# A change to a kernel

A Trainium2 kernel in Tile for eight cores. Each change is traced through the code before it is run; then its result is given, and at the end why.

## The inputs

From the reference program:

~~~python
kernel_name = 'mk_flamingo_gated_d1_seqx_r8_667950'
~~~

The reference program's inputs, by name, type and shape, before any split over the cores:

~~~text
x: bfloat16 [4, 256, 256]
ctx_512: bfloat16 [4, 256, 64]
g_xattn: bfloat16 [1]
g_ffn: bfloat16 [1]
L0_xattn_W_k: bfloat16 [64, 64]
L0_xattn_b_k: bfloat16 [64]
L0_xattn_ln_gamma: bfloat16 [256]
L0_xattn_ln_beta: bfloat16 [256]
L0_ffn_gate_w: bfloat16 [256, 8]
L0_ffn_gate_b: bfloat16 [8]
L0_ffn_w1: bfloat16 [8, 256, 1024]
L0_ffn_b1: bfloat16 [8, 1024]
L0_ffn_w2: bfloat16 [8, 1024, 256]
L0_ffn_b2: bfloat16 [8, 256]
~~~

## The kernel

This version passes the check below.

~~~python
from contextlib import ExitStack
import ml_dtypes
import numpy as np
from concourse import bass, mybir
from concourse.kernels.custom_comms.operand import get_peer_info
from concourse.libnrt import PhysicalAddress
from concourse.libnrt_rust import logical_to_physical_core_id
F32 = mybir.dt.float32
BF16 = mybir.dt.bfloat16
ACT = mybir.ActivationFunctionType
ALU = mybir.AluOpType
AX = mybir.AxisListType
ENG = mybir.EngineType
NB, S, D, F, E = 4, 256, 256, 1024, 8
LE = 4
NS = LE - 1
CAP = 100
P = 128
CA = 160
def input_shard_spec():
    return {
        "x": (("core_a", "core_b"), None, None),
        "ctx_512": (("core_a", "core_b"), None, None),
        "L0_ffn_w1": ("hbm", None, None),
        "L0_ffn_b1": ("hbm", None),
        "L0_ffn_w2": ("hbm", None, None),
        "L0_ffn_b2": ("hbm", None),
    }
def to_rank0(arm):
    rank0 = logical_to_physical_core_id(arm.logical - arm.logical % 8, arm.node_id_4)
    return get_peer_info(arm.pa, PhysicalAddress.from_phys(rank0, node_id=arm.node_id_4))
def kernel(tc, ins, outs):
    nc = tc.nc
    ins = {k: h[tuple(slice(None) for _ in h.shape)] for k, h in ins.items()}
    x_d, ctx_d = ins["x"], ins["ctx_512"]
    out = outs[0][:, :, :]
    v, a, g, pe, sp = nc.vector, nc.scalar, nc.gpsimd, nc.tensor, nc.sync
    ident_d = nc.inline_tensor(np.eye(P, dtype=ml_dtypes.bfloat16), name="ident_const")
    route_d = nc.inline_tensor(np.concatenate(
        [np.triu(np.ones((P, P))), np.tile(np.arange(1, S + 1), (P, 1))], axis=1).astype(ml_dtypes.bfloat16), name="route_const")
    with (
        tc.sbuf_pool(name="const", bufs=1) as cp,
        tc.sbuf_pool(name="work", bufs=2) as wp,
        tc.psum_pool(name="ps", bufs=7) as psa,
        tc.psum_pool(name="pw", bufs=1) as psw,
        tc.manual_schedule(engines={ENG.PE, ENG.Activation, ENG.DVE, ENG.SP, ENG.Pool}),
        ExitStack() as stack,
    ):
        x_sb = cp.tile([P, 2, D], BF16, name="x_sb")
        ctx_sb = cp.tile([P, 2, 64], BF16, name="ctx_sb")
        wk_sb = cp.tile([P, 64], BF16, name="wk_sb")
        ident = cp.tile([P, P], BF16, name="ident")
        gam = cp.tile([64, 256], BF16, name="gam")
        bet = cp.tile([P, 256], BF16, name="bet")
        gg = cp.tile([P, 2], BF16, name="gg")
        b1r = cp.tile([32, P], BF16, name="b1r")
        b2 = cp.tile([P, LE, D], BF16, name="b2")
        gw = cp.tile([P, 2, E], BF16, name="gw")
        gb = cp.tile([P, E], BF16, name="gb")
        route = cp.tile([P, P + S], BF16, name="route")
        tri, iota = route[:, 0:P], route[:, P:P + S]
        w1 = [cp.tile([P, 2, F], BF16, name=f"w1_{e}") for e in range(LE)]
        w2 = [cp.tile([P, 8, D], BF16, name=f"w2_{e}") for e in range(LE)]
        sp.dma_start(out=ctx_sb[:], in_=ctx_d[0].rearrange("(t p) d -> p t d", p=P))
        sp.dma_start(out=ident[:], in_=ident_d[:, :])
        sp.dma_start(out=x_sb[:, 0, :], in_=x_d[0, 0:P, :])
        sp.dma_start(out=x_sb[:, 1, :], in_=x_d[0, P:S, :])
        sp.dma_start(out=gg[:, 0:1], in_=ins["g_xattn"].unsqueeze(0).broadcast_to([P, 1]))
        sp.dma_start(out=bet[:], in_=ins["L0_xattn_ln_beta"].unsqueeze(0).broadcast_to([P, 256]))
        sp.dma_start(out=gw[:], in_=ins["L0_ffn_gate_w"].rearrange("(k p) e -> p k e", p=P))
        def load_w1(e):
            sp.dma_start(out=w1[e][:], in_=ins["L0_ffn_w1"][e].rearrange("(k p) f -> p k f", p=P))
        def load_w2(e, c0=0, c1=8):
            sp.dma_start(out=w2[e][:, c0:c1, :], in_=ins["L0_ffn_w2"][e, c0 * P:c1 * P, :].rearrange("(c p) d -> p c d", p=P))
        load_w1(0)
        sp.dma_start(out=b1r[:], in_=ins["L0_ffn_b1"].rearrange("e (c p) -> (e c) p", p=P))
        sp.dma_start(out=gb[:], in_=ins["L0_ffn_gate_b"].unsqueeze(0).broadcast_to([P, E]))
        sp.dma_start(out=route[:], in_=route_d[:, :])
        load_w2(0)
        for e in range(1, LE):
            load_w1(e)
        for e in range(1, LE):
            if e == LE - 1:
                load_w2(e, 0, 4)
                load_w2(e, 4, 8)
            else:
                load_w2(e)
            if e == 1:
                sp.dma_start(out=b2[:], in_=ins["L0_ffn_b2"].unsqueeze(0).broadcast_to([P, LE, D]))
        g.dma_start(out=wk_sb[0:64, :], in_=ins["L0_xattn_W_k"])
        g.dma_start(out=gam[:], in_=ins["L0_xattn_ln_gamma"].unsqueeze(0).broadcast_to([64, 256]))
        g.dma_start(out=gg[:, 1:2], in_=ins["g_ffn"].unsqueeze(0).broadcast_to([P, 1]))
        near, far = range(1, 4), range(4, 8)
        pieces = [(far, 0, 0, P), (near, 0, 0, D), (far, 0, P, D - P),
                  (near, 1, 0, CA), (far, 1, 0, CA), (near, 1, CA, D - CA), (far, 1, CA, D - CA)]
        every = [cp.tile([P, len(ranks), n], BF16, name=f"every{i}") for i, (ranks, t, c0, n) in enumerate(pieces)]
        fin = [cp.tile([P, 4, D], BF16, name=f"fin{t}") for t in range(2)]
        a.preload_act_table_set("natural_log_exp_and_others")
        negj = cp.tile([P, 256], BF16, name="negj")
        v.memset(negj[:], -1.0 / 256)
        ones = cp.tile([P, P], BF16, name="ones")
        v.memset(ones[:], 1.0)
        cT, gram, tt, ttg, oT0, oT1 = (cp.tile([P, n], BF16, name=name) for name, n in (
            ("cT", 256), ("gram", 64), ("tt", 256), ("ttg", 256), ("oT0", P), ("oT1", P)))
        oT = [oT0, oT1]
        for x in (wk_sb, gram, cT, oT0, tt, ttg, oT1):
            v.memset(x[64:P, :], 0.0)
        first_e = (v.partition_id() % 2) * LE
        pid = nc.partition_id([ENG.Activation, ENG.DVE, ENG.SP])
        warm_ps = psw.tile([P, 2, 256], F32, name="warm_ps", tag="w")
        def warm(n, m=2):
            for _ in range(n):
                pe.matmul(warm_ps[:, 0:m, :], negj[:, 0:P], negj[:].unsqueeze(1).broadcast_to([P, m, 256]), start=True, stop=True)
        warm(4)
        m_ps = psa.tile([64, 1], F32, name="m_ps", tag="a")
        for k in range(2):
            pe.matmul(m_ps[:], ctx_sb[:, k, :], negj[:, 0:1], start=k == 0, stop=k == 1)
        ctxm_ps = psa.tile([P, 64], F32, name="ctxm_ps", tag="a")
        for k in range(2):
            pe.matmul(ctxm_ps[:], negj[:, 0:P], ctx_sb[:, k, :], start=k == 0, stop=k == 1)
        cT_ps = psa.tile([64, 256], F32, name="cT_ps", tag="a")
        for k in range(2):
            pe.matmul(cT_ps[:, k * P:(k + 1) * P], ctx_sb[:, k, :], ident[:], start=True, stop=True)
        g_ps = psa.tile([64, 64], F32, name="g_ps", tag="a")
        pe.matmul(g_ps[:], wk_sb[:], wk_sb[:], start=True, stop=True)
        mneg = cp.tile([64, 1], F32, name="mneg")
        v.tensor_copy(mneg[:], m_ps[:])
        ctxc = cp.tile([P, 2, 64], BF16, name="ctxc")
        v.tensor_tensor(ctxc[:], ctx_sb[:], ctxm_ps[:].unsqueeze(1).broadcast_to([P, 2, 64]), ALU.add)
        a.activation(cT[0:64, :], cT_ps[:], ACT.Identity, bias=mneg[:])
        v.tensor_copy(gram[0:64, :], g_ps[:])
        xT_ps, xT, o_ps, z_ps, zg_ps = [], [], [], [], []
        for t in range(2):
            xT_ps.append(psa.tile([P, 2, P], BF16, name=f"xT_ps{t}", tag="a"))
            xT.append(cp.tile([P, 2, P], BF16, name=f"xT{t}"))
        mv = cp.tile([P, 2, 2], F32, name="mv")
        st = cp.tile([P, 2, 6], F32, name="st")
        epx = cp.tile([P, 2], F32, name="epx")
        def x_transposes(t):
            for jt in range(2):
                pe.transpose(xT_ps[t][:, jt, :], x_sb[:, t, jt * P:(jt + 1) * P], ident[:])
        def eps_keys(t):
            v.bn_aggr(mv[:, t, :], st[:, t, :])
            v.tensor_scalar(epx[:, t:t + 1], mv[:, t, 1:2], 1e-5, 256e-6, ALU.add, ALU.mult)
        def o_mm(t):
            o_ps.append(psa.tile([64, P], F32, name=f"o_ps{t}", tag="a"))
            for jt in range(2):
                pe.matmul(o_ps[t][:], ctxc[:, jt, :], xT[t][:, jt, :], start=jt == 0, stop=jt == 1)
        def z_mm(t):
            z_ps.append(psa.tile([P, 256], F32, name=f"z_ps{t}", tag="a"))
            pe.matmul(z_ps[t][:], oT[t][:], tt[:], start=True, stop=True)
        def zg_mm(t):
            zg_ps.append(psa.tile([P, 256], F32, name=f"zg_ps{t}", tag="a"))
            pe.matmul(zg_ps[t][:], oT[t][:], ttg[:], start=True, stop=True)
        t_ps = [psa.tile([64, 256], F32, name=f"t_ps{i}", tag="a") for i in range(2)]
        tg = cp.tile([P, 2], F32, name="tg")
        tg0 = cp.tile([P, 2], F32, name="tg0")
        hf = cp.tile([P, 1], F32, name="hf")
        tgn = cp.tile([P, 1], F32, name="tgn")
        nm1 = cp.tile([P, 2], F32, name="nm1")
        hm1 = cp.tile([P, 2], F32, name="hm1")
        x_transposes(0)
        v.tensor_copy(xT[0][:], xT_ps[0][:])
        x_transposes(1)
        a.copy(xT[1][:], xT_ps[1][:])
        pe.matmul(t_ps[0][:], gram[:], cT[:], start=True, stop=True)
        v.bn_stats(st[:, 0, :], x_sb[:, 0, :])
        a.copy(tt[0:64, :], t_ps[0][:])
        o_mm(0)
        v.tensor_copy(oT[0][0:64, :], o_ps[0][:])
        pe.matmul(t_ps[1][:], gram[:], cT[:], start=True, stop=True)
        o_mm(1)
        z_mm(0)
        v.tensor_tensor(ttg[0:64, :], t_ps[1][:], gam[:], ALU.mult)
        a.copy(oT[1][0:64, :], o_ps[1][:])
        a.activation(tg0[:], gg[:], ACT.Exp, scale=2.0)
        eps_keys(0)
        zg_mm(0)
        z_mm(1)
        zg_mm(1)
        v.bn_stats(st[:, 1, :], x_sb[:, 1, :])
        g.tensor_scalar(tg0[:], tg0[:], 1.0, None, ALU.add)
        v.reciprocal(tg0[:], tg0[:])
        eps_keys(1)
        l_ps = psa.tile([P, 5, E], F32, name="l_ps", tag="a")
        for t in range(2):
            for k in range(2):
                pe.matmul(l_ps[:, t, :], xT[t][:, k, :], gw[:, k, :], start=k == 0, stop=k == 1)
        for k in range(2):
            pe.matmul(l_ps[:, 4, :], ones[:], gw[:, k, :], start=k == 0, stop=k == 1)
        warm(1)
        b1_ps = psa.tile([P, 32], BF16, name="b1_ps", tag="a")
        pe.transpose(b1_ps[:], b1r[:], ident[:32, :32])
        b1 = cp.tile([P, 32], F32, name="b1")
        def col(name):
            return [cp.tile([P, 1], F32, name=f"{name}{t}") for t in range(2)]
        def wide(name, dt=F32):
            return [cp.tile([P, 256], dt, name=f"{name}{t}") for t in range(2)]
        sz, rs, nmx, sm, s1, r1 = (col(n) for n in ("sz", "rs", "nmx", "sm", "s1", "r1"))
        u, ex, xc, x1c, xh, h = wide("u"), wide("ex", BF16), wide("xc"), wide("x1c", BF16), wide("xh"), wide("h", BF16)
        junk = cp.tile([P, 256], F32, name="junk")
        junkv = cp.tile([P, 256], F32, name="junkv")
        xe = col("xe")
        xx = cp.tile([P, 2], F32, name="xx")
        tgs = cp.tile([P, 1], F32, name="tgs")
        def key_norm(t):
            a.activation(junk[:], z_ps[t][:], ACT.Square, accum_out=sz[t][:])
            a.activation(rs[t][:], sz[t][:], ACT.Ln, scale=1.0 / 256, bias=epx[:, t:t + 1])
            a.activation(rs[t][:], rs[t][:], ACT.Exp, scale=-0.5)
        def logits(t):
            v.scalar_tensor_tensor(u[t][:], zg_ps[t][:], rs[t][:], bet[:], ALU.mult, ALU.add)
            if t == 0:
                v.tensor_scalar(tgs[:], tgn[:], tgn[:], 1e-5, ALU.mult, ALU.add)
            else:
                v.tensor_scalar(xx[:], mv[:, :, 1], tgs[:], None, ALU.add)
            v.tensor_reduce(nmx[t][:], u[t][:], AX.X, ALU.max, negate=True)
        def softmax_exp(t):
            a.activation(ex[t][:], u[t][:], ACT.Exp, bias=nmx[t][:], accum_out=sm[t][:])
        dg = cp.tile([P, P], BF16, name="dg")
        def residual(t):
            v.scalar_tensor_tensor(x1c[t][:], ex[t][:], sm[t][:], xc[t][:], ALU.mult, ALU.add)
        def mean_squares(t):
            a.activation(junk[:], ex[t][:], ACT.Square, scale=1.0 / 16, accum_out=s1[t][:])
        def sum_reciprocal(t):
            v.reciprocal(sm[t][:], sm[t][:])
        def cross(t):
            v.scalar_tensor_tensor(junkv[:], ex[t][:], 2.0 / 256, xc[t][:], ALU.mult, ALU.mult, accum_out=xe[t][:])
        def factor(t):
            v.tensor_scalar(sm[t][:], sm[t][:], tg[:, 0:1], None, ALU.mult)
        def moment(t):
            v.tensor_scalar(s1[t][:], s1[t][:], sm[t][:], xe[t][:], ALU.mult, ALU.add)
        def norm2(t):
            a.activation(r1[t][:], s1[t][:], ACT.Ln, scale=sm[t][:], bias=xx[:, t:t + 1])
            a.activation(r1[t][:], r1[t][:], ACT.Exp, scale=-0.5)
        g.tensor_scalar(tg[:], tg0[:], -2.0, 1.0, ALU.mult, ALU.add)
        g.tensor_scalar(tgn[:], tg[:, 0:1], 1.0 / 256, None, ALU.mult)
        g.tensor_scalar(nm1[:], mv[:, :, 0], tgn[:], -1.0, ALU.add, ALU.mult)
        g.tensor_scalar(xc[0][:], x_sb[:, 0, :], nm1[:, 0:1], None, ALU.add)
        g.tensor_scalar(xc[1][:], x_sb[:, 1, :], nm1[:, 1:2], None, ALU.add)
        g.tensor_scalar(hf[:], tg[:, 1:2], 0.5, None, ALU.mult)
        g.tensor_scalar(hm1[:], nm1[:], -0.5, None, ALU.mult)
        for e in every[:2]:
            g.memset(e[:], 0.0)
        key_norm(0)
        logits(0)
        key_norm(1)
        lx = cp.tile([P, 2, E], F32, name="lx")
        a.copy(lx[:], l_ps[:, 0:2, :])
        softmax_exp(0)
        a.copy(b1[:], b1_ps[:])
        logits(1)
        mean_squares(0)
        sum_reciprocal(0)
        cross(0)
        factor(0)
        softmax_exp(1)
        mean_squares(1)
        moment(0)
        norm2(0)
        sum_reciprocal(1)
        cross(1)
        factor(1)
        residual(0)
        exT, exT_ps = [], []
        for t in range(2):
            exT.append(cp.tile([P, 2, P], BF16, name=f"exT{t}"))
            exT_ps.append(psa.tile([P, 2, P], BF16, name=f"exT_ps{t}", tag="a"))
        def ex_transposes(t):
            for k in range(2):
                pe.transpose(exT_ps[t][:, k, :], ex[t][:, k * P:(k + 1) * P], ident[:])
            a.copy(exT[t][:], exT_ps[t][:])
        def ex_logits(t):
            for k in range(2):
                pe.matmul(l_ps[:, 2 + t, :], exT[t][:, k, :], gw[:, k, :], start=k == 0, stop=k == 1)
        ex_transposes(0)
        warm(2)
        ex_transposes(1)
        warm(2)
        warm(1, 1)
        hT = cp.tile([P, 2, S], BF16, name="hT")
        def h_transposes(t):
            if t == 0:
                for k, copy in enumerate((v.tensor_copy, a.copy)):
                    hT_ps = psa.tile([P, P], F32, name="hT_ps0", tag="a")
                    pe.matmul(hT_ps[:], x1c[0][:, k * P:(k + 1) * P], dg[:], start=True, stop=True)
                    copy(hT[:, k, 0:P], hT_ps[:])
                for i in range(2):
                    ex_logits(i)
                warm(1)
            else:
                hT_ps = psa.tile([P, 2, P], BF16, name="hT_ps1", tag="a")
                for k in range(2):
                    pe.transpose(hT_ps[:, k, :], h[t][:, k * P:(k + 1) * P], ident[:])
                v.tensor_copy(hT[:, :, P:S], hT_ps[:])
        acc, b2c = wide("acc"), wide("b2c")
        y = wide("y", BF16)
        hid = [cp.tile([P, 8, S], BF16, name=f"hid{e}") for e in range(1)]
        def up_mm(ph, e, ft, t0, n):
            for k in range(2):
                pe.matmul(ph, w1[e][:, k, ft * P:(ft + 1) * P], hT[:, k, t0:t0 + n], start=k == 0, stop=k == 1)
        def down_mm(po, t, fts, c0=0, n=D):
            for ft in fts:
                pe.matmul(po[:], hid[0][:, ft, t * P:(t + 1) * P], w2[0][:, ft, c0:c0 + n], start=ft == 0, stop=ft == 7)
        v.tensor_scalar(dg[:], ident[:], r1[0][:], None, ALU.mult)
        moment(1)
        residual(1)
        a.activation(r1[1][:], s1[1][:], ACT.Ln, scale=sm[1][:], bias=xx[:, 1:2])
        h_transposes(0)
        a.activation(r1[1][:], r1[1][:], ACT.Exp, scale=-0.5)
        a.preload_act_table_set("gelu_apprx_tanh_and_others")
        for e in every[2:]:
            g.memset(e[:], 0.0)
        cc = stack.enter_context(tc.collective(
            replica_groups=[list(range(8))], shared_outs=[e[:] for e in every], sems=len(pieces)))
        lg = cp.tile([P, 2, E], F32, name="lg")
        for t in range(2):
            v.scalar_tensor_tensor(lg[:, t, :], l_ps[:, 4, :], nm1[:, t:t + 1], lx[:, t, :], ALU.mult, ALU.add)
        v.tensor_scalar(h[1][:], x1c[1][:], r1[1][:], None, ALU.mult)
        for t in range(2):
            v.scalar_tensor_tensor(lg[:, t, :], l_ps[:, 2 + t, :], sm[t][:], lg[:, t, :], ALU.mult, ALU.add)
        for t in range(2):
            v.scalar_tensor_tensor(lg[:, t, :], lg[:, t, :], r1[t][:], gb[:], ALU.mult, ALU.add)
        ph0 = [[psa.tile([P, 4, P], F32, name="ph", tag="a"), psa.tile([P, 4, P], F32, name="ph", tag="a")],
               [psa.tile([P, 4, P], F32, name="ph", tag="a"), psw.tile([P, 4, P], F32, name="ph", tag="w")]]
        def up0(t, ft):
            up_mm(ph0[t][ft // 4][:, ft % 4, :], 0, ft, t * P, P)
        def gelu0(t, ft):
            a.activation(hid[0][:, ft, t * P:(t + 1) * P], ph0[t][ft // 4][:, ft % 4, :], ACT.Gelu_apprx_tanh, bias=b1[:, ft:ft + 1])
        for ft in range(8):
            up0(0, ft)
            if ft == 1:
                h_transposes(1)
                v.tensor_scalar(h[0][:], x1c[0][:], r1[0][:], None, ALU.mult)
        for ft in range(4):
            up0(1, ft)
        for t in range(2):
            g.tensor_scalar(xh[t][:], x1c[t][:], 0.5, hm1[:, t:t + 1], ALU.mult, ALU.add)
        mx = cp.tile([P, 2, 8], F32, name="mx")
        hs = cp.tile([P, 2], F32, name="hs")
        th = cp.tile([P, 2, E], F32, name="th")
        ge = cp.tile([P, 2, E], F32, name="ge")
        comb = cp.tile([P, 2, E], F32, name="comb")
        cl = cp.tile([P, 2, LE], F32, name="cl")
        for t in range(2):
            v.max(mx[:, t, :], lg[:, t, :])
        sel = cp.tile([P, 2, NS], BF16, name="sel")
        routed = cp.tile([P, 2, NS], F32, name="routed")
        place = cp.tile([P, 2, NS], F32, name="place")
        count = cp.tile([1, 1], mybir.dt.int32, name="count")
        v.tensor_tensor(sel[:], lg[:, :, bass.ds(first_e + 1, NS)], mx[:, :, 1:2].broadcast_to([P, 2, NS]), ALU.is_ge)
        v.tensor_tensor(hs[:], mx[:, :, 0], mx[:, :, 1], ALU.add)
        v.tensor_copy(routed[:], sel[:])
        v.scalar_tensor_tensor(th[:], hs[:].unsqueeze(2).broadcast_to([P, 2, E]), -0.5, lg[:], ALU.mult, ALU.add)
        v.tensor_tensor(ge[:], lg[:], mx[:, :, 1:2].broadcast_to([P, 2, E]), ALU.is_ge)
        for ft in range(5):
            gelu0(0, ft)
        a.activation(th[:], th[:], ACT.Tanh)
        for ft in range(5, 8):
            gelu0(0, ft)
        place_ps = psa.tile([P, 3, NS], F32, name="place_ps", tag="a")
        pe.matmul(place_ps[:, 0, :], tri, sel[:, 0, :], start=True, stop=True)
        pe.matmul(place_ps[:, 1, :], ones[:], sel[:, 0, :], start=True, stop=False)
        pe.matmul(place_ps[:, 1, :], tri, sel[:, 1, :], start=False, stop=True)
        pe.matmul(place_ps[:, 2, :], ones[:], sel[:, 0, :], start=True, stop=False)
        pe.matmul(place_ps[:, 2, :], ones[:], sel[:, 1, :], start=False, stop=True)
        for ft in range(4, 8):
            up0(1, ft)
        for ft in range(3):
            gelu0(1, ft)
        class Round:
            def __init__(self, first, n):
                self.n, self.late = n, first > 0
                self.copy = a.copy if self.late else v.tensor_copy
                self.iota = iota[:, first:first + n]
                self.parts = [(c, min(CAP, n - c)) for c in range(0, n, CAP)]
                np_ = len(self.parts)
                self.hot = cp.tile([P, NS, 2, n], BF16, name=f"hot{first}")
                self.hotw = cp.tile([P, NS, 2, n], BF16, name=f"hotw{first}")
                self.back = cp.tile([CAP, np_, NS, 2, P], BF16, name=f"back{first}")
                self.hd = cp.tile([P, NS, 2, n], BF16, name=f"hd{first}")
                self.hid = cp.tile([P, NS, 8, n], BF16, name=f"hid_{first}")
                self.y = cp.tile([CAP, np_, NS, D], BF16, name=f"y_{first}")
            def psum(self, shape, dt, name):
                return psw.tile(shape, dt, name=name, tag="w") if self.late else psa.tile(shape, dt, name=name, tag="a")
            def slots(self, j):
                for t in range(2):
                    (g if self.late else v).tensor_scalar(self.hot[:, j, t, :], self.iota, (place if self.late else place_ps)[:, t, j:j + 1],
                                    routed[:, t, j:j + 1], ALU.is_equal, ALU.mult)
            def dispatch(self, j):
                ps = self.psum([P, 2, self.n], F32, "hd_ps")
                for k in range(2):
                    for t in range(2):
                        pe.matmul(ps[:, k, :], h[t][:, k * P:(k + 1) * P], self.hot[:, j, t, :], start=t == 0, stop=t == 1)
                return ps
            def dispatched(self, j, ps):
                self.copy(self.hd[:, j, :, :], ps[:])
            def up(self, j):
                per = 512 // self.n
                cuts = [0, 1, 3, 8] if j == 0 and per >= 5 else [*range(0, 8, per), 8]
                for fts in map(range, cuts, cuts[1:]):
                    f0 = fts[0]
                    ph = self.psum([P, per, self.n], F32, "ph")
                    for ft in fts:
                        for k in range(2):
                            pe.matmul(ph[:, ft - f0, :], w1[1 + j][:, k, ft * P:(ft + 1) * P], self.hd[:, j, k, :],
                                      start=k == 0, stop=k == 1)
                    b = (1 + j) * 8 + f0
                    if not self.late and j == NS - 1:
                        n = len(fts)
                        v.tensor_tensor(ph[:, 0:n, :], ph[:, 0:n, :], b1[:, b:b + n].unsqueeze(2).broadcast_to([P, n, self.n]), ALU.add)
                        a.activation(self.hid[:, j, fts[0]:fts[-1] + 1, :], ph[:, 0:n, :], ACT.Gelu_apprx_tanh)
                        continue
                    for ft in fts:
                        b = (1 + j) * 8 + ft
                        a.activation(self.hid[:, j, ft, :], ph[:, ft - f0, :], ACT.Gelu_apprx_tanh, bias=b1[:, b:b + 1])
            def weights(self, j):
                for t in range(2):
                    (g if self.late else v).tensor_scalar(self.hotw[:, j, t, :], self.iota, place[:, t, j:j + 1],
                                    cl[:, t, 1 + j:2 + j], ALU.is_equal, ALU.mult)
            def transposes(self):
                for i, (c, m) in enumerate(self.parts):
                    ps = self.psum([m, NS, 2, P], BF16, "back_ps")
                    for j in range(NS):
                        for t in range(2):
                            pe.transpose(ps[:, j, t, :], self.hotw[:, j, t, c:c + m], ident[:])
                    self.copy(self.back[0:m, i, :, :, :], ps[:])
            def down_ps(self, w=D):
                return [self.psum([m, w], F32, "po") for c, m in self.parts]
            def down_mm(self, po, j, fts, c0=0, w=D):
                for (c, m), ps in zip(self.parts, po):
                    for ft in fts:
                        pe.matmul(ps[:], self.hid[:, j, ft, c:c + m], w2[1 + j][:, ft, c0:c0 + w], start=ft == 0, stop=ft == 7)
            def down_bias(self, po, j, c0=0, w=D):
                for i, ((c, m), ps) in enumerate(zip(self.parts, po)):
                    v.tensor_tensor(self.y[0:m, i, j, c0:c0 + w], ps[:], b2[0:m, 1 + j, c0:c0 + w], ALU.add)
            def down(self, j, c0=0, w=D):
                po = self.down_ps(w)
                self.down_mm(po, j, range(8), c0, w)
                self.down_bias(po, j, c0, w)
            def down_t(self, j):
                ps = self.psum([P, 2, self.n], F32, "po")
                for k in range(2):
                    for ft in range(8):
                        pe.matmul(ps[:, k, :], w2[1 + j][:, ft, k * P:(k + 1) * P], self.hid[:, j, ft, :], start=ft == 0, stop=ft == 7)
                yT = cp.tile([P, 2, self.n], BF16, name=f"yT{j}")
                v.tensor_copy(yT[:], ps[:])
                return yT
            def down_back(self, j, yT):
                ps = self.psum([self.n, 2, P], BF16, "po")
                for k in range(2):
                    pe.transpose(ps[:, k, :], yT[:, k, :], ident[:])
                v.tensor_tensor(self.y[0:self.n, 0, j, :], ps[:].rearrange("p k d -> p (k d)"), b2[0:self.n, 1 + j, :], ALU.add)
            def down_late(self, j):
                for i, (c, m) in enumerate(self.parts):
                    ps = self.psum([m, D], F32, "po")
                    for ft in range(8):
                        pe.matmul(ps[:], self.hid[:, j, ft, c:c + m], w2[1 + j][:, ft, :], start=ft == 0, stop=ft == 7)
                    a.copy(junk[0:m, :], ps[:])
                    g.tensor_tensor(self.y[0:m, i, j, :], junk[0:m, :], b2[0:m, 1 + j, :], ALU.add)
            def combine(self, into, js):
                t, c0, n, ps = into
                terms = [(i, m, j) for j in js for i, (c, m) in enumerate(self.parts)]
                for i, m, j in terms:
                    pe.matmul(ps[:], self.back[0:m, i, j, t, :], self.y[0:m, i, j, c0:c0 + n],
                              start=j == 0 and i == 0, stop=j == NS - 1 and i == len(self.parts) - 1)
        later = Round(CAP, S - CAP)
        first = Round(0, CAP)
        po0 = psa.tile([P, D], F32, name="po", tag="a")
        down_mm(po0, 0, range(2))
        first.slots(0)
        first.slots(1)
        ps = [first.dispatch(0)]
        down_mm(po0, 0, range(2, 4))
        ps.append(first.dispatch(1))
        down_mm(po0, 0, range(4, 6))
        first.dispatched(0, ps[0])
        v.tensor_scalar(th[:], th[:], 1.0, hf[:], ALU.add, ALU.mult)
        first.slots(2)
        v.tensor_tensor(comb[:], th[:], ge[:], ALU.mult)
        first.dispatched(1, ps[1])
        v.tensor_copy(cl[:], comb[:, :, bass.ds(first_e, LE)])
        v.tensor_copy(place[:], place_ps[:, 0:2, :])
        v.tensor_reduce(count[:], place_ps[0:1, 2, :], AX.X, ALU.max)
        first.up(0)
        down_mm(po0, 0, range(6, 8))
        ps.append(first.dispatch(2))
        v.tensor_scalar(acc[0][:], po0[:], cl[:, 0, 0:1], None, ALU.mult)
        first.dispatched(2, ps[2])
        for t in range(2):
            g.tensor_scalar(b2c[t][:], b2[:, 0, :], cl[:, t, 0:1], None, ALU.mult)
            g.tensor_tensor(xh[t][:], xh[t][:], b2c[t][:], ALU.add)
            if t == 0:
                g.tensor_tensor(acc[t][:], acc[t][:], xh[t][:], ALU.add)
        first.weights(0)
        for j in range(1, NS):
            if j == NS - 1:
                first.weights(j)
            first.up(j)
            if j < NS - 1:
                first.weights(j)
        for ft in range(3, 8):
            gelu0(1, ft)
        yT0 = first.down_t(0)
        first.transposes()
        yT1 = first.down_t(1)
        first.down_back(0, yT0)
        for c0 in (0, P):
            first.down(2, c0, P)
            if c0 == 0:
                first.down_back(1, yT1)
        def sum_ps(n):
            return psa.tile([P, n], F32, name="po", tag="a")
        sums = [(0, 0, P, sum_ps(P)), (0, P, P, sum_ps(P)), (1, 0, D, sum_ps(D))]
        def finish(t, c0, n, ps):
            dst, src = (y, acc) if t == 0 else (acc, xh)
            v.tensor_tensor(dst[t][:, c0:c0 + n], src[t][:, c0:c0 + n], ps[:], ALU.add)
        first.combine(sums[0], range(NS))
        finish(*sums[0])
        first.combine(sums[1], range(2))
        first.combine(sums[2], range(2))
        first.combine(sums[1], [2])
        finish(*sums[1])
        first.combine(sums[2], [2])
        finish(*sums[2])
        for c0, n in ((0, CA), (CA, D - CA)):
            po = sum_ps(n)
            down_mm(po, 1, range(8), c0, n)
            v.scalar_tensor_tensor(y[1][:, c0:c0 + n], po[:], cl[:, 1, 0:1], acc[1][:, c0:c0 + n], ALU.mult, ALU.add)
        most = nc.values_load(count[:], engines=[ENG.PE, ENG.Activation, ENG.Pool],
                              skip_runtime_bounds_check_because="the count is only compared")
        with tc.If(most > CAP):
            for j in range(NS):
                later.slots(j)
                later.dispatched(j, later.dispatch(j))
                later.weights(j)
            later.transposes()
            for j in range(NS):
                later.up(j)
                later.down_late(j)
            for t in range(2):
                ps = later.psum([P, D], F32, "po")
                later.combine((t, 0, D, ps), range(NS))
                a.copy(junk[:], ps[:])
                g.tensor_tensor(y[t][:], y[t][:], junk[:], ALU.add)
        for arm in tc.SwitchCoreId([ENG.Pool], n=256):
            rank = arm.logical % 8
            if rank == 0:
                cc.wait_entry_barrier(synchronizes=[e[:] for e in every])
                chip = [type(arm)(k, n=256) for k in range(256)]
                chip = [p for p in chip if p.node_id_4 == arm.node_id_4 and 0 <= p.logical - arm.logical < 8]
                for i, (ranks, t, c0, n) in enumerate(pieces):
                    peers = [p for p in chip if p.logical - arm.logical in ranks]
                    cc.wait_inc(cc.sems[i], sum(to_rank0(p).peer_dma_mask.bit_count() for p in peers), acquire=[every[i][:]])
            else:
                to = to_rank0(arm)
                for i, (ranks, t, c0, n) in enumerate(pieces):
                    if rank in ranks:
                        cc.remote_dma(every[i][:, rank - ranks[0], :], y[t][:, c0:c0 + n], remote_sem=cc.sems[i],
                                      pid=to.peer_pid, routing_id=to.peer_routing_id, dma_engine_mask=to.peer_dma_mask)
        with tc.If(pid == 0):
            for i, (ranks, t, c0, n) in enumerate(pieces):
                cols = slice(c0, c0 + n)
                if ranks is near:
                    v.tensor_tensor(fin[t][:, 0, cols], y[t][:, cols], every[i][:, 0, :], ALU.add)
                    v.tensor_tensor(fin[t][:, 1, cols], every[i][:, 1, :], every[i][:, 2, :], ALU.add)
                else:
                    ev = every[i][:].rearrange("p (b h) d -> p b h d", h=2)
                    v.tensor_tensor(fin[t][:, 2:4, cols], ev[:, :, 0, :], ev[:, :, 1, :], ALU.add)
                if c0 + n == D:
                    b = slice(0, 2) if ranks is near else slice(2, 4)
                    (a if ranks is near else sp).dma_start(out=out[b, t * P:(t + 1) * P, :].rearrange("b p d -> p b d"), in_=fin[t][:, b, :])
~~~

## The check

Each version is built for the chip and then run in the instruction-level simulator with its race detector on. The run must end, and the outputs must be finite and agree with the reference within bounds. A version can fail by a data race, a semaphore race, a deadlock, NaN or inf, wrong values, a read of memory that it has not written, or a refusal by the build. The simulator fills memory that was never written with NaN and refuses most reads of bytes that still belong to an earlier tile. Tile gives a tile its slot at its first write; tiles of one tag take their slots in the order in which the code first writes them, while other ready work may be reordered; a deadlock over slots is found when the kernel is built.

## Change 1, to the kernel above

~~~diff
--- before.py
+++ after.py
@@ -90,10 +90,16 @@
         g.dma_start(out=wk_sb[0:64, :], in_=ins["L0_xattn_W_k"])
         g.dma_start(out=gam[:], in_=ins["L0_xattn_ln_gamma"].unsqueeze(0).broadcast_to([64, 256]))
         g.dma_start(out=gg[:, 1:2], in_=ins["g_ffn"].unsqueeze(0).broadcast_to([P, 1]))
-        near, far = range(1, 4), range(4, 8)
+        near, far = range(4), range(4, 8)
         pieces = [(far, 0, 0, P), (near, 0, 0, D), (far, 0, P, D - P),
                   (near, 1, 0, CA), (far, 1, 0, CA), (near, 1, CA, D - CA), (far, 1, CA, D - CA)]
         every = [cp.tile([P, len(ranks), n], BF16, name=f"every{i}") for i, (ranks, t, c0, n) in enumerate(pieces)]
+        own = [[(c0, n, every[i][:, 0, :]) for i, (ranks, t, c0, n) in enumerate(pieces) if ranks is near and t == tt] for tt in range(2)]
+        arrive = [e[:, 1:, :] if ranks is near else e[:] for e, (ranks, t, c0, n) in zip(every, pieces)]
+        def y_cols(t, c0, n):
+            for o0, on, ap in own[t]:
+                if o0 <= c0 and c0 + n <= o0 + on:
+                    return ap[:, c0 - o0:c0 - o0 + n]
         fin = [cp.tile([P, 4, D], BF16, name=f"fin{t}") for t in range(2)]
         a.preload_act_table_set("natural_log_exp_and_others")
         negj = cp.tile([P, 256], BF16, name="negj")
@@ -293,7 +299,6 @@
                     pe.transpose(hT_ps[:, k, :], h[t][:, k * P:(k + 1) * P], ident[:])
                 v.tensor_copy(hT[:, :, P:S], hT_ps[:])
         acc, b2c = wide("acc"), wide("b2c")
-        y = wide("y", BF16)
         hid = [cp.tile([P, 8, S], BF16, name=f"hid{e}") for e in range(1)]
         def up_mm(ph, e, ft, t0, n):
             for k in range(2):
@@ -311,7 +316,7 @@
         for e in every[2:]:
             g.memset(e[:], 0.0)
         cc = stack.enter_context(tc.collective(
-            replica_groups=[list(range(8))], shared_outs=[e[:] for e in every], sems=len(pieces)))
+            replica_groups=[list(range(8))], shared_outs=arrive, sems=len(pieces)))
         lg = cp.tile([P, 2, E], F32, name="lg")
         for t in range(2):
             v.scalar_tensor_tensor(lg[:, t, :], l_ps[:, 4, :], nm1[:, t:t + 1], lx[:, t, :], ALU.mult, ALU.add)
@@ -512,8 +517,8 @@
             return psa.tile([P, n], F32, name="po", tag="a")
         sums = [(0, 0, P, sum_ps(P)), (0, P, P, sum_ps(P)), (1, 0, D, sum_ps(D))]
         def finish(t, c0, n, ps):
-            dst, src = (y, acc) if t == 0 else (acc, xh)
-            v.tensor_tensor(dst[t][:, c0:c0 + n], src[t][:, c0:c0 + n], ps[:], ALU.add)
+            dst, src = (y_cols(t, c0, n), acc) if t == 0 else (acc[t][:, c0:c0 + n], xh)
+            v.tensor_tensor(dst, src[t][:, c0:c0 + n], ps[:], ALU.add)
         first.combine(sums[0], range(NS))
         finish(*sums[0])
         first.combine(sums[1], range(2))
@@ -525,7 +530,7 @@
         for c0, n in ((0, CA), (CA, D - CA)):
             po = sum_ps(n)
             down_mm(po, 1, range(8), c0, n)
-            v.scalar_tensor_tensor(y[1][:, c0:c0 + n], po[:], cl[:, 1, 0:1], acc[1][:, c0:c0 + n], ALU.mult, ALU.add)
+            v.scalar_tensor_tensor(y_cols(1, c0, n), po[:], cl[:, 1, 0:1], acc[1][:, c0:c0 + n], ALU.mult, ALU.add)
         most = nc.values_load(count[:], engines=[ENG.PE, ENG.Activation, ENG.Pool],
                               skip_runtime_bounds_check_because="the count is only compared")
         with tc.If(most > CAP):
@@ -541,31 +546,28 @@
                 ps = later.psum([P, D], F32, "po")
                 later.combine((t, 0, D, ps), range(NS))
                 a.copy(junk[:], ps[:])
-                g.tensor_tensor(y[t][:], y[t][:], junk[:], ALU.add)
+                for c0, n, ap in own[t]:
+                    g.tensor_tensor(ap, ap, junk[:, c0:c0 + n], ALU.add)
         for arm in tc.SwitchCoreId([ENG.Pool], n=256):
             rank = arm.logical % 8
             if rank == 0:
-                cc.wait_entry_barrier(synchronizes=[e[:] for e in every])
+                cc.wait_entry_barrier(synchronizes=arrive)
                 chip = [type(arm)(k, n=256) for k in range(256)]
                 chip = [p for p in chip if p.node_id_4 == arm.node_id_4 and 0 <= p.logical - arm.logical < 8]
                 for i, (ranks, t, c0, n) in enumerate(pieces):
                     peers = [p for p in chip if p.logical - arm.logical in ranks]
-                    cc.wait_inc(cc.sems[i], sum(to_rank0(p).peer_dma_mask.bit_count() for p in peers), acquire=[every[i][:]])
+                    cc.wait_inc(cc.sems[i], sum(to_rank0(p).peer_dma_mask.bit_count() for p in peers), acquire=[arrive[i]])
             else:
                 to = to_rank0(arm)
                 for i, (ranks, t, c0, n) in enumerate(pieces):
                     if rank in ranks:
-                        cc.remote_dma(every[i][:, rank - ranks[0], :], y[t][:, c0:c0 + n], remote_sem=cc.sems[i],
+                        cc.remote_dma(every[i][:, rank - ranks[0], :], y_cols(t, c0, n), remote_sem=cc.sems[i],
                                       pid=to.peer_pid, routing_id=to.peer_routing_id, dma_engine_mask=to.peer_dma_mask)
         with tc.If(pid == 0):
             for i, (ranks, t, c0, n) in enumerate(pieces):
                 cols = slice(c0, c0 + n)
-                if ranks is near:
-                    v.tensor_tensor(fin[t][:, 0, cols], y[t][:, cols], every[i][:, 0, :], ALU.add)
-                    v.tensor_tensor(fin[t][:, 1, cols], every[i][:, 1, :], every[i][:, 2, :], ALU.add)
-                else:
-                    ev = every[i][:].rearrange("p (b h) d -> p b h d", h=2)
-                    v.tensor_tensor(fin[t][:, 2:4, cols], ev[:, :, 0, :], ev[:, :, 1, :], ALU.add)
+                ev = every[i][:].rearrange("p (b h) d -> p b h d", h=2)
+                b = slice(0, 2) if ranks is near else slice(2, 4)
+                v.tensor_tensor(fin[t][:, b, cols], ev[:, :, 0, :], ev[:, :, 1, :], ALU.add)
                 if c0 + n == D:
-                    b = slice(0, 2) if ranks is near else slice(2, 4)
                     (a if ranks is near else sp).dma_start(out=out[b, t * P:(t + 1) * P, :].rearrange("b p d -> p b d"), in_=fin[t][:, b, :])
~~~

### Trace

1. Hunks in order.
 - Hunk 1: `near` goes from `range(1, 4)` to `range(4)`, so the tiles `every1`, `every3` and `every5` get four slots instead of three. New names are `own`, `arrive` and `y_cols`.
 - Hunk 2: `y = wide("y", BF16)` is removed.
 - Hunk 3: `shared_outs` becomes `arrive`.
 - Hunk 4: `finish` writes `y_cols(...)` for t = 0.
 - Hunk 5: the last `scalar_tensor_tensor` writes `y_cols(1, c0, n)`.
 - Hunk 6: the overflow branch adds into `own[t]` pieces. The barrier and `acquire` use `arrive`, the remote source is `y_cols`, and the final sum is one form for near and far.
 - No PSUM tag or bank changes. The semaphores are still `cc.sems[0..6]`.

2. Shapes and space. Pieces 1, 3 and 5 are `(near, 0, 0, D)`, `(near, 1, 0, CA)` and `(near, 1, CA, D - CA)`. Each grows by one slot: 512 + 320 + 192 = 1024 bytes per partition. The removed `y` pair was 2 × 256 × 2 = 1024 bytes. The growth is nil.

3. Does `y_cols` ever return None?
 - `own[0]` is `[(0, 256, every1[:,0,:])]`. `own[1]` is `[(0, 160, every3[:,0,:]), (160, 96, every5[:,0,:])]`.
 - `finish` calls (0,0,128) and (0,128,128), and both lie in 0..256.
 - Hunk 5 calls (1,0,160) and (1,160,96), an exact match each time.
 - The remote sources are (0,0,128), (0,0,256), (0,128,128), then (1,0,160) twice and (1,160,96) twice. All are found.
 - The `tt` in the comprehension has its own scope, so the later tile `tt` is untouched.

4. Who writes slot 0, and in what order against the memsets? `for e in every[:2]: g.memset(e[:], 0.0)` and the later loop over `every[2:]` clear whole tiles on Pool, slot 0 included. The sums are written by DVE later in the code: `finish(*sums[0])`, `finish(*sums[1])` and the two `scalar_tensor_tensor` calls. Both are tracked accesses of one tile, so Tile orders the second after the first. After the writes, `every1[:,0,:]` is full (columns 0..127, then 128..255), and `every3` and `every5` are full as well. No unwritten bytes are read there.

5. Operand legality. DVE writes bf16 into SBUF, with `acc` in SBUF and `ps` in PSUM, so there is only one PSUM input. The Pool add `g.tensor_tensor(ap, ap, junk[:, c0:c0 + n], ALU.add)` touches SBUF only. Its columns agree with `own`, and `junk` is written by the `a.copy` just before it in the branch. All of these operands start at partition 0, so the quadrant warning for two SBUF inputs does not apply.

6. Can a remote write collide with rank 0's own sum? Rank 1 writes `every[i][:, 1 - 0, :]`, rank 3 writes slot 3, and rank 0 never enters the `else` arm. Far rank 4 writes slot 4 − 4 = 0 of a far tile, and rank 7 writes slot 3. On the receiving core, near slot 0 is written only locally. `arrive` covers slots 1..3 for near tiles and all slots for far ones, so the barrier covers exactly the remote targets. The bytes are disjoint. How the builder treats a sliced shared output is not shown.

7. The final sum. With `h=2`, `ev[:, :, 0, :]` is slots 0 and 2, and `ev[:, :, 1, :]` is slots 1 and 3. For near that gives b = 0 as rank 0 + rank 1 and b = 1 as rank 2 + rank 3, the same pairs as before. Far gives 4+5 and 6+7 into `slice(2, 4)`. Shapes are [P, 2, n] on all three operands. The values would be right if this point is reached.

8. The semaphore counts, which depend on `ranks` too. The waiting side on rank 0 is:
 `chip = [p for p in chip if p.node_id_4 == arm.node_id_4 and 0 <= p.logical - arm.logical < 8]`
 `peers = [p for p in chip if p.logical - arm.logical in ranks]`
 `cc.wait_inc(cc.sems[i], sum(to_rank0(p).peer_dma_mask.bit_count() for p in peers), ...)`
 Does rank 0 itself enter `peers`? `chip` keeps differences 0..7, so it contains the arm itself with difference 0.
 - Piece 0 (far): differences 4, 5, 6, 7, so four peers.
 - Piece 1 (near): differences 0, 1, 2, 3, so four peers. With the old `range(1, 4)` there were three.
 - Piece 3 and piece 5 (near): again four.
 - Piece 6 (far): four.

9. The incrementing side. `cc.remote_dma(... remote_sem=cc.sems[i] ...)` stands under `else:`, so it runs only for ranks 1..7, filtered by `if rank in ranks`.
 - Piece 0: ranks 4..7 send, four senders against four counted.
 - Piece 1: `rank in range(4)` holds for ranks 1, 2 and 3, so three senders against four counted.
 - Pieces 3 and 5: three against four.
 If each mask has m bits, `cc.sems[1]` ends at 3m while the wait asks for 4m. Nothing else in the printed code increments `cc.sems[1]`: rank 0 writes its slot with plain DVE instructions that carry no such increment.

10. Is there an escape? The extra term is `to_rank0(arm)` for rank 0, which is `get_peer_info(arm.pa, <the same core>)`. If its mask were 0, the sum would be right. If the call refused a core as its own peer, the build would stop. The body of `get_peer_info` is not printed, and the Trainium skill does not say what a self-peer mask is. For a copy from a core to itself a nonempty engine mask is the natural reading, and the code takes `bit_count()` without a filter for rank 0.

11. What follows on rank 0. Pool first passes the wait for `sems[0]`, whose count matches, then stands at the wait for `sems[1]`, which never gets its last m increments. The acquired `arrive[1]` feeds the DVE sums of `fin[0]`, so those and the output DMAs never start. No schedule avoids it, since the deficit is in the count. The Trainium skill's hang page names an unsatisfiable semaphore wait as a usual cause of a kernel hang.

12. Weighing. Storage, slot indices, pairing and operand legality hold. The fault is that `range(4)` now serves both as slot layout and as the list of counted senders, and rank 0 is counted without sending. The forecast is a hang of rank 0 at the wait for piece 1. A refusal of the self-peer lookup at build comes second, and an empty self mask, which would let it pass, third.

Verdict before the run: it deadlocks (chance of passing: 7 in 100).

### Result

The version deadlocked.

~~~text
concourse.bass_interp.DeadlockException: Deadlock detected!
 Core 0 deadlocked waiting for Sem116 (DVE_88), sem=92 is_ge 94 in instruction I-2000
 Core 0 deadlocked waiting for Sem116 (DVE_88), sem=92 is_ge 93 in instruction I-1998
~~~

## Trying a fix

Steps 8 and 9 hold the fault: four peers counted, three sending. Core 0's Sem116 (DVE_88) stays at 92, so I-1998 (93) and I-2000 (94) starve, likely the first two output DMAs behind piece 1's sum. The count must leave out rank 0, while `range(4)` keeps the layout.

~~~diff
--- before.py
+++ after.py
@@ -556,5 +556,5 @@
                 chip = [p for p in chip if p.node_id_4 == arm.node_id_4 and 0 <= p.logical - arm.logical < 8]
                 for i, (ranks, t, c0, n) in enumerate(pieces):
-                    peers = [p for p in chip if p.logical - arm.logical in ranks]
+                    peers = [p for p in chip if p.logical != arm.logical and p.logical - arm.logical in ranks]
                     cc.wait_inc(cc.sems[i], sum(to_rank0(p).peer_dma_mask.bit_count() for p in peers), acquire=[arrive[i]])
             else:
~~~

Pieces 1, 3 and 5 now count ranks 1, 2 and 3, exactly the cores that send. The far pieces still count four, since the difference 0 is not in `range(4, 8)`. Tiles, slots and space stay as they were. The remaining risk is a fault that the hang hid, such as a race between the sliced `arrive` buffers and the local slot 0. Their bytes are disjoint and the memsets come earlier, so a pass is likely. Chance of passing: 88 in 100.

The patched version passed the check.

The run confirms that the one surplus term per near piece was the whole deadlock, and that no other fault the check can see lay behind it; the patched version was not run on a chip. The patch cures the fault: the announced count now equals what ranks 1 to 3 send. It adds no order and gives up neither an overlap nor a part of the change. A separate range for the senders would serve equally.

## Why change 1 failed

An announced count has to equal what the senders add. `cc.wait_inc` executes nothing by default; it makes this core's later reads and writes of the acquired buffers wait for that count. The DVE sum over the buffer is therefore what starves.

The same `peers` line was safe before the change because `near = range(1, 4)` left out difference 0.

A chip would be harmed too: the missing increments have no sender.

The trace in hindsight. Steps 8 and 9 decide it.

Step 11 is false in two places. "Pool first passes the wait for `sems[0]`" and "then stands at the wait for `sems[1]`": `cc.wait_inc` has no `block_collective=True` here and holds no engine; the reader of `arrive[1]` on DVE is held. "feeds the DVE sums of `fin[0]`, so those and the output DMAs never start" takes in too much: piece 0's sum into `fin[0]` reads only `every0`, whose count is met. Step 12 repeats the first error in "a hang of rank 0 at the wait for piece 1": what hangs is the DVE sum that reads piece 1's buffer, with the work behind it.

Step 10 left the self mask open, since `get_peer_info` is not printed. The runs settle it: the build accepted the self lookup, and dropping its term alone ended the deadlock, so the mask was not empty.

To carry over. When a rank range is widened so that a core's own result gets a slot in a receive buffer, recount every other use of that range, above all the announced increments: a core that sends nothing to itself must not be counted among the senders.
